# Four stacked graph layers over a dense 4096-node adjacency matrix

A Trainium2 kernel in raw Bass, and a series of changes to it. Each change is traced through the code, then its result is given.

A Python `Planner` lays out one list of steps, and every engine program walks that same list and issues the kinds of step it owns. The sync engine loads `x` and streams adjacency tiles through the nine slots of `tiles`, waiting before each reload for the readers of the old tile. The tensor engine multiplies tiles into main and chain PSUM banks and puts transposes, folds and supports in small ones. The vector engine evacuates main banks, normalises, and sums each panel's tiles in `row_acc`, which shares memory with `recips`; gpsimd takes the powers and builds diagonals, and the scalar engine takes the radial seeds and stores, while the vector engine writes the radial masks. Counting semaphores such as `products_done`, `small_done`, `rows_added` and `tile_loaded` order the engines.

## The inputs

The reference program's inputs, by name, type and shape:

~~~text
x: float32 [4096, 128]
adj: float32 [4096, 4096]
L0_gnn_W: float32 [128, 128]
L0_gnn_b: float32 [128]
L0_gnn_gamma: float32 [128]
L0_gnn_beta: float32 [128]
L1_gnn_W: float32 [128, 128]
L1_gnn_b: float32 [128]
L2_gnn_W: float32 [128, 128]
L2_gnn_B: float32 [128]
L2_gnn_mu: float32 [1]
L2_gnn_sigma: float32 [1]
L3_gnn_weight: float32 [128, 128]
L3_gnn_bias: float32 [128]
~~~

## The kernel

This version passes the check below. Parts that the changes do not touch are left out, as marked.

~~~python
import concourse.bass as bass
from concourse import mybir
from contextlib import ExitStack
P = 128
N = 4096
PANEL = 512
NP = N // PANEL
B = PANEL // P
NBLK = N // P
TILE_SLOTS = 9
S_SLOTS = 3
KEEP_GAP = 0
Y_SLOTS = 2
MAIN_BANKS, CHAIN_BANKS, SMALL_BANKS = 3, 2, 3
IN, L0, L1A, L1B, L2, L3 = "input", 0, 1, 2, 3, 4
LN_EPS = 1e-5
BN_EPS = 1e-5
DEG_EPS = 1e-6
TINY = 1e-18
CUTOFF = 0.5
SUPPORT_AT = 3
X_REST_AT = 3
BURST = 1
def kept_in_dram(i, j):
    return (i + j) % 2 == 0
STAGES = {
    IN: [(0, "norm"), (1, "scale"), (2, "transpose"), (3, "support")],
    "degree": [(1, "fold"), (5, "degree_row")],
    "batch_norm": [(0, "bn_apply"), (1, "untranspose"), (1, "norm"), (2, "scale")],
    L1A: [(2, "dense")],
    L1B: [(1, "dense"), (2, "norm"), (4, "transpose"), (5, "support")],
    L2: [(1, "untranspose"), (1, "norm")],
    L3: [(1, "dense")],
}
MAKES = {("degree", "fold"): (L0, 2), ("batch_norm", "scale"): (L1A, 1), (L1A, "dense"): (L1B, 1),
         (L1B, "support"): (L2, 1), (L2, "norm"): (L3, 2)}
def sweeps():
    up = range(NP)
    fresh_last = lambda i, rest: [*range(i - 1), *rest, *range(max(i - 1, 0), i)]
    rows = [(i, j, False, j <= i) for i in up for j in fresh_last(i, range(i + 1, NP)) + [i]]
    l0 = [(i, j, True, False) for i in up for j in range(i + 1, NP)]
    l1a = [(i, j, True, False) for j in up for i in (0, 1)] + [(1, 0, False, True)]
    l1a += [(i, j, True, j < i) for i in range(2, NP) for j in fresh_last(i, range(i, NP))]
    turn = [(1, 1), (2, 2), (0, 0), (1, 0), (2, 1), (2, 0)]
    turn += [(i, j) for i in range(3, NP) for j in fresh_last(i, [i])]
    l1b = [(NP - 1 - i, NP - 1 - j, True, j < i) for i, j in turn]
    l2 = [(i, j, True, j < i) for i, j in turn]
    l3 = [(i, j, True, False) for i in up for j in range(i, NP)]
    return [(None, L0, rows), (L0, None, l0), (L1A, L1B, l1a), (L1B, L2, l1b), (L2, L3, l2), (L3, None, l3)]
class Step:
    def __init__(self, kind, layer=None, i=0, j=0, visit=None, k=None, e=None, bank=None, bank_uses=0, bank_free=0,
                 group=None, first=False, last=False, operand=None, products=0, ready=None, stages=None,
                 norm=None, ev=None, ev_free=0, rows=None, rows_free=0, ht=None, ht_free=0, ht_e=None,
                 support=None, diag_free=0, acc_free=0, chain_count=0, main_count=0, n=None, diagonal=False, used=0,
# ... lines 55 to 71 left out
class Planner:
    def __init__(self):
        self.steps, self.visits = [], []
        self.tick = 0
        self.count = dict.fromkeys(["product", "main", "chain", "small", "norm", "first_norms", "result"], 0)
        self.readers = {"ev": [], "rows": [], "ht": []}
        self.open = []
        self.late = []
        self.made_by, self.due, self.made = {}, {}, {}
        self.silu_norms = []
        self.bursts = False
        self.groups, self.bank_user = {}, {}
        self.size = {}
    def emit(self, kind, **fields):
        self.steps.append(Step(kind, **fields))
        return self.steps[-1]
    def small(self, kind, **fields):
        e = self.count["small"]
        self.count["small"] += 1
        return self.emit(kind, e=e, bank=e % SMALL_BANKS, bank_uses=e // SMALL_BANKS, **fields)
    def take(self, buffer):
        readers = self.readers[buffer]
        readers.append(None)
        n = len(readers) - 1
        return {buffer: n, buffer + "_free": readers[n - 2] + 1 if n >= 2 else 0}
# ... lines 97 to 160 left out
    def begin(self, layer, i, start, **fields):
        panel = Step("panel", layer=layer, i=i, stages=[(start + d, w) for d, w in STAGES[layer]], **fields)
        self.open.append(panel)
        return panel
    def run_due(self):
        for panel in self.open:
            while panel.stages and panel.stages[0][0] <= self.tick:
                self.stage(panel)
        self.open = [p for p in self.open if p.stages]
        ready = [t for t in self.late if self.due.get((t[1], t[3]), 1 << 30) <= self.tick]
        kept = [t for t in self.late if t[0] <= len(self.visits) - TILE_SLOTS + 2]
        if kept or len(ready) >= (BURST if self.bursts else 1):
            for t in ready + [t for t in kept if t not in ready]:
                self.late.remove(t)
                self.product(*t, "chain")
            self.run_due()
    def take_until(self, made, what):
        while what not in made:
            self.stage(next(panel for panel in self.open if panel.stages))
    def need(self, layer, j):
        self.take_until(self.made_by, (layer, j))
    def product(self, v, layer, i, j, kind):
# ... lines 183 to 213 left out
        else:
            ev = self.take("ev")
            self.emit("main_evacuate", layer=layer, i=i, bank=g.bank, k=k,
                      chain_count=self.made.get(("partial", layer, i), 0), **ev)
            self.begin(layer, i, self.tick, ready=("main", n), **ev)
    def radial_steps(self):
        products = [s for s in self.steps if s.kind == "product"]
        keeps = [s for s in products if s.layer == L1A and kept_in_dram(s.i, s.j)]
        uses = [s for s in products if s.layer == L2]
        at = {}
        seeds, masks, freed, before = [], [], [], 0
        counts = {"masked": 0, "cleared": 0}
        slot_loads, slot_stores = [0] * S_SLOTS, [0] * S_SLOTS
        stored = {}
        def place(k, order, step):
            at.setdefault(k, []).append((order, step))
        for n, s in enumerate(keeps + uses):
            keep, slot = s.layer == L1A, n % S_SLOTS
            fields = dict(n=n, visit=s.visit, i=s.i, j=s.j)
            free = freed[n - S_SLOTS] if n >= S_SLOTS else (0, None)
            before = max(before, free[0])
            if keep or not kept_in_dram(s.i, s.j):
                m = len(masks)
                ahead = (0, 1, 2, 3) if keep else (-8, -6, -5, -3)
                seed = max(s.k + ahead[0], seeds[-1] + KEEP_GAP if keep and seeds else 0, masks[m - Y_SLOTS] if m >= Y_SLOTS else 0, seeds[-1] if seeds else 0)
                newton = max(s.k + ahead[1], seed + 1, before)
                exp = max(s.k + ahead[2], newton + 1)
                mask = max(s.k + ahead[3], exp + 1)
                seeds.append(seed)
                masks.append(mask)
                before = newton
                counts["masked"] += 1
                counts["cleared"] += s.i == s.j
                ready = ("masked", counts["masked"], counts["cleared"] if s.i == s.j else 0)
                for kind, k, order in (("radial_seed", seed, n), ("radial_newton", newton, n + 0.1),
                                       ("radial_exp", exp, n + 1.4), ("radial_mask", mask, n + 1.5)):
                    step = Step(kind, **fields)
                    step.m, step.free, step.ready = m, free[1], ready
                    place(k, order, step)
                if keep:
                    slot_stores[slot] += 1
                    step = Step("radial_store", **fields)
# ... lines 256 to 276 left out
    def tile_loads(self):
        first, last = {}, {}
        for v in self.visits:
            v.k = v.radial = v.added = 0
        for t, s in enumerate(self.steps):
            uses_tile = s.kind in ("row_add", "radial_seed", "radial_newton", "radial_mask") or s.kind == "product" and s.layer != L2
            if not uses_tile:
                continue
            v = self.visits[s.visit]
            if s.kind == "product":
                v.k = s.k + 1
            elif s.kind == "row_add":
                v.added = s.visit + (1 if s.n else 2)
            elif s.kind == "radial_mask":
                v.radial = s.ready[1]
            first.setdefault(s.visit, t)
            last[s.visit] = t
        loads, at = {}, -1
        for v in range(len(self.visits)):
            if v >= TILE_SLOTS:
                at = max(at, last.get(v - TILE_SLOTS, -1))
                if v in first:
                    assert at < first[v], ("a tile is kept too long", v)
            loads.setdefault(at, []).append(v)
        steps = [Step("load", visit=v) for v in loads.get(-1, [])]
        for t, s in enumerate(self.steps):
            steps.append(s)
            steps += [Step("load", visit=v) for v in loads.get(t, [])]
        self.steps = steps
    def run(self):
        all_sweeps = sweeps()
        for main, chain, tiles in all_sweeps:
            for i, _, m, ch in tiles:
                for key, on in ((("main", main, i), m), (("chain", chain, i), ch)):
                    self.size[key] = self.size.get(key, 0) + on
        for n, (main, chain, tiles) in enumerate(all_sweeps):
            if chain == L0:
                for i in range(NP):
                    self.begin(IN, i, i if i < 2 else NP * (i - 1) + SUPPORT_AT)
            if main == L1A:
                self.emit("layer3_degrees", e=self.made["fold", NP - 1])
                self.made["bias3"] = self.small("batch_norm").e
                for i in range(NP):
                    self.begin("batch_norm", i, self.tick + i)
                while (L1A, 0) not in self.made_by:
                    self.run_due()
                    self.tick += 1
            self.bursts = chain == L0
            self.run_due()
            for i, j, m, ch in tiles:
                v = len(self.visits)
                self.visits.append(Step("visit", i=i, j=j))
                if chain == L0:
                    self.emit("row_add", visit=v, i=i, n=v % NP, last=v % NP == NP - 1,
                              acc_free=self.made.get(("fold", i - 2), -1) + 1)
                    if j == i:
                        self.begin("degree", i, self.tick)
                if m:
                    self.product(v, main, i, j, "main")
                if ch:
                    if self.due.get((chain, j), 1 << 30) <= self.tick and not self.bursts:
                        self.product(v, chain, i, j, "chain")
                    else:
                        self.late.append((v, chain, i, j))
                if chain == L0:
                    self.tick += 1
                self.run_due()
        while self.open or self.late:
            self.tick += 1
            self.run_due()
        self.radial_steps()
        self.tile_loads()
        return self.steps, self.visits
def graph_layers_kernel(nc, x_in, adj_in, w0, b0, gamma, beta, w1, b1, w2, b2, mu, sigma, w3, b3, out):
    fp32 = mybir.dt.float32
    ACT = mybir.ActivationFunctionType
    ALU = mybir.AluOpType
    steps, visits = Planner().run()
    with ExitStack() as ctx:
        def sb(name, shape):
            return ctx.enter_context(nc.sbuf_tensor(name, shape, fp32))
        def sem(name):
            return ctx.enter_context(nc.semaphore(name))
        kept = nc.dram_tensor("kept_weights", [NP, NP, P, B, PANEL], fp32, kind="Internal").ap()
        tiles = sb("tiles", [P, TILE_SLOTS, B, PANEL])
        weights = sb("weights", [P, S_SLOTS, B, PANEL])
        recips = sb("recips", [P, Y_SLOTS, B, PANEL])
        x = sb("x", [P, NBLK, P])
        operands = [sb("operand_a", [P, NBLK, P]), sb("operand_b", [P, NBLK, P])]
        partial = sb("partial", [P, NP, PANEL])
        row_acc = recips
        degree_rows = weights[:, 0:2].rearrange("p s b n -> p (s b) n")
        operand_of = {L0: operands[1], L1A: operands[0], L1B: operands[1], L2: operands[0], L3: operands[1]}
        support0 = operands[0]
        sums_t = sb("sums_t", [P, 2, PANEL])
# ... lines 372 to 403 left out
        def psum(name):
            return ctx.enter_context(nc.psum_tensor(name, [P, PANEL], fp32))
        banks = {"main": [psum(f"main_{b}") for b in range(MAIN_BANKS)],
                 "chain": [psum(f"chain_{b}") for b in range(CHAIN_BANKS)]}
        small = [psum(f"small_{b}") for b in range(SMALL_BANKS)]
        def by_block(ap):
            return ap.rearrange("p (b n) -> p b n", b=B)
        tile_loaded = [sem(f"tile_loaded_{s}") for s in range(TILE_SLOTS)]
        x_loaded = [sem("x_loaded_first"), sem("x_loaded_rest")]
        first_consts_loaded = sem("first_consts_loaded")
        consts_loaded = sem("consts_loaded")
        zeroed = sem("zeroed")
        consts_made = sem("consts_made")
        bias3_taken = sem("bias3_taken")
        products_done = sem("products_done")
        small_done = sem("small_done")
        small_taken = [sem(f"small_taken_{b}") for b in range(SMALL_BANKS)]
        main_taken = sem("main_taken")
        chain_taken = sem("chain_taken")
        rows_added = sem("rows_added")
        blocks_added = sem("blocks_added")
        layer0_out = sem("layer0_out")
        bn_applied = sem("bn_applied")
        normed = sem("normed")
        variance_ready = sem("variance_ready")
        rstd_ready = sem("rstd_ready")
        shift_ready = sem("shift_ready")
        degree_ready = sem("degree_ready")
        operand0_ready = sem("operand0_ready")
        diag_ready = sem("diag_ready")
        degree3_in_ready = sem("degree3_in_ready")
        degree3_raw = sem("degree3_raw")
        bn_variance_ready = sem("bn_variance_ready")
# ... lines 437 to 454 left out
        CONSTS_LOADED = 16 * len(consts)
        CONSTS_MADE = 4
        def wait_loaded(engine, v):
            engine.wait_ge(tile_loaded[v % TILE_SLOTS], 16 * (v // TILE_SLOTS + 1))
        def wait_taken(engine, e):
            engine.wait_ge(small_taken[e % SMALL_BANKS], e // SMALL_BANKS + 1)
        def wait_slot_free(engine, free):
            if free is None:
                return
            if free[0] == "stored":
                engine.wait_ge(weights_stored[free[1]], 16 * free[2])
            else:
                engine.wait_ge(products_done, free[1])
        def wait_weights(engine, ready):
            if ready[0] == "loaded":
                engine.wait_ge(weights_loaded[ready[1]], 16 * ready[2])
            else:
                engine.wait_ge(weights_masked, ready[1])
                if ready[2]:
                    engine.wait_ge(diagonal_cleared, ready[2])
        block = ctx.enter_context(nc.Block())
        @block.sync
        def _(sp):
            sp.dma_start(x[:, 0:2 * B, :], x_in[:, 0:2 * B, :]).then_inc(x_loaded[0], 16)
            for s in steps:
                if s.kind == "load":
                    n, v = s.visit, visits[s.visit]
                    if n == X_REST_AT:
                        sp.dma_start(x[:, 2 * B:NBLK, :], x_in[:, 2 * B:NBLK, :]).then_inc(x_loaded[1], 16)
                    if n >= TILE_SLOTS:
                        old = visits[n - TILE_SLOTS]
                        if old.k:
                            sp.wait_ge(products_done, old.k)
                        if old.added:
                            sp.wait_ge(rows_added, old.added)
                        if old.radial:
                            sp.wait_ge(weights_masked, old.radial)
                    sp.dma_start(tiles[:, n % TILE_SLOTS, :, :], adj_in[v.i, v.j, :, :, :])\
                        .then_inc(tile_loaded[n % TILE_SLOTS], 16)
                elif s.kind == "radial_load":
                    sp.wait_ge(weights_stored[s.stored[0]], 16 * s.stored[1])
                    wait_slot_free(sp, s.free)
                    sp.dma_start(weights[:, s.n % S_SLOTS, :, :], kept[s.i, s.j, :, :, :])\
                        .then_inc(weights_loaded[s.n % S_SLOTS], 16)
        @block.gpsimd
        def _(pool):
            nc.gpsimd.memset(ident[:, :], 0.0).then_inc(zeroed, 1)
            nc.gpsimd.memset(ones[:, :], 1.0).then_inc(consts_made, 1)
            nc.gpsimd.memset(tiny[:, :], TINY).then_inc(consts_made, 1)
            nc.gpsimd.memset(minus_half[:, :], -0.5).then_inc(consts_made, 1)
            pool.wait_ge(zeroed, 1)
            nc.gpsimd.affine_select(out=ident[:, :], in_=ident[:, :], compare_op=ALU.not_equal, fill=1.0, base=0,
                                    pattern=[[-1, P]], channel_multiplier=1).then_inc(consts_made, 1)
            pool.wait_ge(consts_made, CONSTS_MADE)
            for s in steps:
                if s.kind == "norm":
                    h = s.norm % 2
                    pool.wait_ge(variance_ready, s.norm + 1)
                    nc.gpsimd.tensor_tensor(ln_rstd[:, h, :], ln_var[:, h, :], minus_half[:, 0:B], ALU.pow)\
                        .then_inc(rstd_ready, 1)
                    if s.layer in (IN, "batch_norm"):
                        pool.wait_ge(rstd_ready, s.norm + 1)
                        nc.gpsimd.tensor_tensor(ln_shift[:, h, :], ln_negmean[:, h, :], ln_rstd[:, h, :], ALU.mult)\
                            .then_inc(shift_ready, 1)
                elif s.kind == "fold":
                    blocks = slice(B * s.i, B * s.i + B)
                    wait_taken(pool, s.e)
                    nc.gpsimd.tensor_tensor(d0[:, blocks], deg_in[:, blocks], minus_half[:, 0:B], ALU.pow)\
                        .then_inc(degree_ready, 1)
                    pool.wait_ge(degree_ready, s.i + 1)
                    wait_taken(pool, s.support)
                    d = d0[:, blocks].unsqueeze(2).broadcast_to([P, B, P])
                    nc.gpsimd.tensor_tensor(operand_of[L0][:, blocks, :], support0[:, blocks, :], d, ALU.mult)\
                        .then_inc(operand0_ready, 1)
                    if s.i:
                        pool.wait_ge(small_done, s.diag_free)
                    nc.gpsimd.tensor_tensor(diag[:, :, :], ident[:, :].unsqueeze(1).broadcast_to([P, B, P]), d,
                                            ALU.mult).then_inc(diag_ready, 1)
                elif s.kind == "layer3_degrees":
                    pool.wait_ge(degree3_in_ready, 1)
                    nc.gpsimd.tensor_tensor(d3[:, :], deg3_in[:, 0, :], minus_half[:, :], ALU.pow)\
                        .then_inc(degree3_raw, 1)
                elif s.kind == "batch_norm":
                    pool.wait_ge(bn_variance_ready, 1)
                    nc.gpsimd.tensor_tensor(bn_rstd[:, :], bn_var[:, :], minus_half[:, 0:1], ALU.pow)\
                        .then_inc(bn_rstd_ready, 1)
                elif s.kind == "radial_mask" and s.i == s.j:
                    pool.wait_ge(weights_masked, s.ready[1])
                    w = weights[:, s.n % S_SLOTS, :, :]
                    nc.gpsimd.affine_select(out=w, in_=w, compare_op=ALU.not_equal, fill=0.0, base=0,
                                            pattern=[[-P, B], [1, PANEL]], channel_multiplier=-1)\
                        .then_inc(diagonal_cleared, 1)
        @block.scalar
        def _(act):
            order = [0]
            def then(ins):
                order[0] += 1
                ins.then_inc(act_order, 1)
                act.wait_ge(act_order, order[0])
# ... lines 554 to 559 left out
            for s in steps:
# ... lines 561 to 611 left out
                elif s.kind == "radial_seed":
                    y = recips[:, s.m % Y_SLOTS, :, :]
                    wait_loaded(act, s.visit)
                    if s.m >= Y_SLOTS:
                        act.wait_ge(weights_masked, s.m - Y_SLOTS + 1)
                    if s.m == 0:
                        act.wait_ge(radial_ready, 1)
# ... lines 619 to 631 left out
                elif s.kind == "radial_store":
                    wait_weights(act, s.ready)
                    act.dma_start(kept[s.i, s.j, :, :, :], weights[:, s.n % S_SLOTS, :, :])\
                        .then_inc(weights_stored[s.n % S_SLOTS], 16)
            act.wait_ge(stored[0], 16 * (NP // 2))
            act.wait_ge(stored[1], 16 * (NP // 2))
        @block.vector
        def _(dve):
            order = [0]
            def then(ins):
                order[0] += 1
                ins.then_inc(dve_order, 1)
                dve.wait_ge(dve_order, order[0])
            def over_blocks(ap):
                return ap.unsqueeze(2).broadcast_to([P, B, P])
            def layer_norm(s, to):
# ... lines 648 to 655 left out
                if s.layer in (IN, "batch_norm"):
                    if s.norm >= 2:
                        dve.wait_ge(normed, s.norm - 1)
                    then(nc.vector.tensor_scalar(ln_negmean[:, h, :], ln_mv[:, :, 0], -1.0, None, ALU.mult))
                    nc.vector.tensor_scalar(ln_var[:, h, :], ln_mv[:, :, 1], LN_EPS, None, ALU.add)\
                        .then_inc(variance_ready, 1)
                    return
                nc.vector.tensor_scalar(ln_var[:, h, :], ln_mv[:, :, 1], LN_EPS, None, ALU.add)\
                    .then_inc(variance_ready, 1)
                then(nc.vector.tensor_tensor(scratch[:, h, :, :], xs, over_blocks(ln_mv[:, :, 0]), ALU.subtract))
                dve.wait_ge(rstd_ready, s.norm + 1)
                scale = ln_rstd[:, h, :]
                if s.layer == L2:
                    then(nc.vector.tensor_tensor(ln_scale[:, :], scale, d3[:, B * s.i:B * s.i + B], ALU.mult))
                    scale = ln_scale[:, :]
                nc.vector.scalar_tensor_tensor(out=to, in0=scratch[:, h, :, :], scalar=0.0, in1=over_blocks(scale),
                                               op0=ALU.max, op1=ALU.mult).then_inc(normed, 1)
            dve.wait_ge(x_loaded[0], 16)
            dve.wait_ge(consts_made, CONSTS_MADE)
            for s in steps:
                blocks = slice(B * s.i, B * s.i + B)
                if s.kind == "row_add":
                    acc = row_acc[:, s.i % 2, :, :]
                    wait_loaded(dve, s.visit)
                    tile = tiles[:, s.visit % TILE_SLOTS, :, :]
                    if s.n == 1:
                        if s.i >= 2:
                            dve.wait_ge(small_done, s.acc_free)
                        before = tiles[:, (s.visit - 1) % TILE_SLOTS, :, :]
                        nc.vector.tensor_tensor(acc, before, tile, ALU.add).then_inc(rows_added, 2)
                    elif s.n:
                        dve.wait_ge(rows_added, s.visit)
                        nc.vector.tensor_tensor(acc, acc, tile, ALU.add).then_inc(rows_added, 1)
                    if s.last:
                        dve.wait_ge(rows_added, s.visit + 1)
                        then(nc.vector.tensor_tensor(acc[:, 0:2, :], acc[:, 0:2, :], acc[:, 2:4, :], ALU.add))
                        nc.vector.tensor_tensor(acc[:, 0, :], acc[:, 0, :], acc[:, 1, :], ALU.add)\
                            .then_inc(blocks_added, 1)
                elif s.kind == "fold":
                    dve.wait_ge(small_done, s.e + 1)
                    sums = small[s.bank][:, 0:B]
                    nc.vector.tensor_copy(row_sum[:, blocks], sums)
                    nc.vector.tensor_scalar(deg_in[:, blocks], sums, DEG_EPS, None, ALU.add)\
                        .then_inc(small_taken[s.bank], 1)
                elif s.kind == "layer3_degrees":
                    wait_taken(dve, s.e)
                    then(nc.vector.tensor_scalar(deg3_in[:, 0, :], row_sum[:, :], 1.0, None, ALU.add))
                    then(nc.vector.tensor_scalar(deg3_in[:, 1, :], deg3_in[:, 0, :], 0.0, None, ALU.is_gt))
                    nc.vector.tensor_scalar(deg3_in[:, 0, :], deg3_in[:, 0, :], 1e-30, None, ALU.max)\
                        .then_inc(degree3_in_ready, 1)
                    dve.wait_ge(degree3_raw, 1)
                    then(nc.vector.tensor_tensor(d3[:, :], d3[:, :], deg3_in[:, 1, :], ALU.mult))
                elif s.kind == "layer0_evacuate":
                    part = partial[:, s.i, :]
                    dve.wait_ge(chain_taken, s.chain_count)
                    if s.k is not None:
                        dve.wait_ge(products_done, s.k + 1)
                        nc.vector.tensor_tensor(part, banks["main"][s.bank][:, :], part, ALU.add)\
                            .then_inc(main_taken, 1)
                        dve.wait_ge(main_taken, s.i + 1)
# ... lines 716 to 718 left out
                elif s.kind == "batch_norm":
                    dve.wait_ge(layer0_out, NP)
                    then(nc.vector.bn_aggr(bn_mv[:, :], bn_stats[:, :, :].rearrange("p n s -> p (n s)")))
                    nc.vector.tensor_scalar(bn_var[:, :], bn_mv[:, 1:2], BN_EPS, None, ALU.add)\
# ... lines 723 to 729 left out
                    dve.wait_ge(small_done, s.e + 1)
                    then(nc.vector.tensor_copy(radial[:, 0:2], small[s.bank][:, P:P + 2]))
                    then(nc.vector.reciprocal(radial[:, 2:3], radial[:, 0:1]))
                    then(nc.vector.tensor_scalar(radial[:, 3:4], radial[:, 1:2], radial[:, 1:2], -2.0, ALU.mult, ALU.mult))
                    then(nc.vector.reciprocal(radial[:, 5:6], radial[:, 3:4]))
                    nc.vector.tensor_copy(radial[:, 4:5], radial[:, 5:6]).then_inc(radial_ready, 1)
                    nc.vector.tensor_copy(bias3[:, :], small[s.bank][:, 0:P]).then_inc(small_taken[s.bank], 1)
                elif s.kind == "main_evacuate":
                    dve.wait_ge(products_done, s.k + 1)
                    if s.ev_free:
                        dve.wait_ge(small_done, s.ev_free)
                    to = sums_t[:, s.ev % 2, :]
                    if s.chain_count:
                        dve.wait_ge(chain_taken, s.chain_count)
                        nc.vector.tensor_tensor(to, banks["main"][s.bank][:, :], partial[:, s.i, :], ALU.add)\
                            .then_inc(main_taken, 1)
                    else:
                        nc.vector.tensor_copy(to, banks["main"][s.bank][:, :]).then_inc(main_taken, 1)
                elif s.kind == "norm":
                    xs = x[:, blocks, :]
                    if s.norm == 2:
                        dve.wait_ge(x_loaded[1], 16)
                    if s.e is not None:
                        dve.wait_ge(small_done, s.e + 1)
                        nc.vector.tensor_tensor(xs, xs, by_block(small[s.e % SMALL_BANKS][:, :]), ALU.add)\
                            .then_inc(small_taken[s.e % SMALL_BANKS], 1)
                        wait_taken(dve, s.e)
                    if s.layer == L1B:
                        wait_taken(dve, s.silu_e)
                        then(nc.vector.tensor_tensor(xs, xs, silu[:, s.silu % 2, :, :], ALU.add))
                    if s.layer == L1B:
                        if s.rows_free:
                            dve.wait_ge(small_done, s.rows_free)
                        layer_norm(s, rows[:, s.rows % 2, :, :])
                    elif s.layer == L2:
                        layer_norm(s, operand_of[L3][:, blocks, :])
                    else:
                        layer_norm(s, None)
                elif s.kind == "dense" and s.layer == L3:
                    xs = x[:, blocks, :]
                    if s.result == 0:
                        wait_taken(dve, s.bias3)
# ... lines 772 to 790 left out
                elif s.kind == "radial_mask":
                    dve.wait_ge(exp_done, s.m + 1)
                    nc.vector.scalar_tensor_tensor(
                        out=weights[:, s.n % S_SLOTS, :, :], in0=tiles[:, s.visit % TILE_SLOTS, :, :], scalar=CUTOFF,
                        in1=recips[:, s.m % Y_SLOTS, :, :], op0=ALU.is_lt, op1=ALU.mult).then_inc(weights_masked, 1)
        @block.tensor
        def _(pe):
            def wait_operand(made_by):
                what, n = made_by
                if what == "small":
                    wait_taken(pe, n)
                elif what == "norm":
                    pe.wait_ge(normed, n + 1)
                elif what == "pool":
                    pe.wait_ge(operand0_ready, n + 1)
            def wait_sums(ready):
                what, n = ready
                if what == "main":
                    pe.wait_ge(main_taken, n + 1)
                else:
                    pe.wait_ge(bn_applied, n)
            pe.wait_ge(consts_made, CONSTS_MADE)
            pe.wait_ge(first_consts_loaded, 32)
            for s in steps:
                if s.bank_uses:
                    pe.wait_ge(small_taken[s.bank], s.bank_uses)
                if s.kind == "product":
                    if s.layer == L2:
                        wait_weights(pe, s.ready)
                        moving = weights[:, s.n % S_SLOTS, :, :]
                    else:
                        wait_loaded(pe, s.visit)
                        moving = tiles[:, s.visit % TILE_SLOTS, :, :]
                    wait_operand(s.operand)
                    if s.first and s.bank_free:
                        pe.wait_ge(main_taken if s.group == "main" else chain_taken, s.bank_free)
                    bank = banks[s.group][s.bank]
                    for b in range(B):
# ... lines 829 to 844 left out
                elif s.kind == "untranspose":
                    wait_sums(s.ready)
                    for b in range(B):
                        last = nc.tensor.transpose(small[s.bank][:, b * P:b * P + P],
                                                   sums_t[:, s.ev % 2, b * P:b * P + P], ident[:, :])
                    last.then_inc(small_done, 1)
                elif s.kind == "transpose":
                    pe.wait_ge(normed, s.norm + 1)
                    for b in range(B):
                        last = nc.tensor.transpose(small[s.bank][:, b * P:b * P + P], rows[:, s.rows % 2, b, :],
                                                   ident[:, :])
                    last.then_inc(small_done, 1)
                elif s.kind == "support":
                    wait_taken(pe, s.ht_e)
                    w = 0 if s.layer == IN else 2
                    for b in range(B):
                        to = small[s.bank][:, b * P:b * P + P]
                        nc.tensor.matmul(to, rows_t[:, s.ht % 2, b * P:b * P + P], w_sb[:, w, :],
                                         start=True, stop=False)
                        last = nc.tensor.matmul(to, ones[0:1, :], row_vec[0:1, w, :], start=False, stop=True)
                    last.then_inc(small_done, 1)
                elif s.kind == "fold":
                    pe.wait_ge(blocks_added, s.i + 1)
                    for b in range(B):
                        last = nc.tensor.matmul(small[s.bank][:, b:b + 1], row_acc[:, s.i % 2, 0, b * P:b * P + P],
                                                ones[:, 0:1], start=True, stop=True)
                    last.then_inc(small_done, 1)
                elif s.kind == "degree_row":
                    pe.wait_ge(diag_ready, s.i + 1)
                    nc.tensor.matmul(small[s.bank][:, :], ones[:, :], diag[:, :, :].rearrange("p b n -> p (b n)"),
                                     start=True, stop=True).then_inc(small_done, 1)
                elif s.kind == "batch_norm":
                    pe.wait_ge(consts_loaded, CONSTS_LOADED)
                    nc.tensor.matmul(small[s.bank][:, 0:P], ones[0:1, :], row_vec[0:1, 3, :], start=True, stop=True)
                    nc.tensor.matmul(small[s.bank][:, P:P + 2], ones[0:1, :], radial_in[0:1, :],
                                     start=True, stop=True).then_inc(small_done, 1)
_INS = ["x", "adj", "L0_gnn_W", "L0_gnn_b", "L0_gnn_gamma", "L0_gnn_beta", "L1_gnn_W", "L1_gnn_b", "L2_gnn_W",
        "L2_gnn_B", "L2_gnn_mu", "L2_gnn_sigma", "L3_gnn_weight", "L3_gnn_bias"]
_OUTS = [((4096, 128), "float32")]
def kernel(**inputs):
    import numpy as _np
    import concourse.bacc as _bacc
    from concourse import mybir as _mybir
    from concourse.bass_utils import run_bass_kernel_spmd as _run
    nc = _bacc.Bacc("TRN2", target_bir_lowering=False, num_devices=1)
    arrays, args = {}, []
    for name in _INS:
# ... lines 892 to 897 left out
        args.append(nc.dram_tensor(f"in_{name}_dram", a.shape, _mybir.dt.from_np(a.dtype), kind="ExternalInput").ap())
    for i, (shape, dtype) in enumerate(_OUTS):
        dt = _mybir.dt.from_np(_np.dtype(dtype))
        args.append(nc.dram_tensor(f"out_{i}_dram", shape, dt, kind="ExternalOutput").ap())
# ... lines 902 to 906 left out
~~~

## The check

Each version is built for the chip and then run in the instruction-level simulator with its race detector on. The run must end, and the outputs must be finite and agree with the reference within bounds. A version can fail by a data race (a PSUM bank conflict among them), a semaphore race, a deadlock, NaN or inf, wrong values, a read of memory that it has not written, or a refusal by the build. The simulator fills memory that was never written with NaN and refuses most reads of bytes that still belong to an earlier tile.

## Change 1, to the kernel above

This one passes the check and is taken as given; a later change starts from it.

~~~diff
--- before.py
+++ after.py
@@ -9,7 +9,6 @@
 NBLK = N // P
 TILE_SLOTS = 9
 S_SLOTS = 3
-KEEP_GAP = 0
 Y_SLOTS = 2
 MAIN_BANKS, CHAIN_BANKS, SMALL_BANKS = 3, 2, 3
 IN, L0, L1A, L1B, L2, L3 = "input", 0, 1, 2, 3, 4
@@ -19,7 +18,6 @@
 TINY = 1e-18
 CUTOFF = 0.5
 SUPPORT_AT = 3
-X_REST_AT = 3
 BURST = 1
 def kept_in_dram(i, j):
     return (i + j) % 2 == 0
@@ -27,7 +25,7 @@
     IN: [(0, "norm"), (1, "scale"), (2, "transpose"), (3, "support")],
     "degree": [(1, "fold"), (5, "degree_row")],
     "batch_norm": [(0, "bn_apply"), (1, "untranspose"), (1, "norm"), (2, "scale")],
-    L1A: [(2, "dense")],
+    L1A: [(1, "dense")],
     L1B: [(1, "dense"), (2, "norm"), (4, "transpose"), (5, "support")],
     L2: [(1, "untranspose"), (1, "norm")],
     L3: [(1, "dense")],
@@ -235,7 +233,7 @@
             if keep or not kept_in_dram(s.i, s.j):
                 m = len(masks)
                 ahead = (0, 1, 2, 3) if keep else (-8, -6, -5, -3)
-                seed = max(s.k + ahead[0], seeds[-1] + KEEP_GAP if keep and seeds else 0, masks[m - Y_SLOTS] if m >= Y_SLOTS else 0, seeds[-1] if seeds else 0)
+                seed = max(s.k + ahead[0], masks[m - Y_SLOTS] if m >= Y_SLOTS else 0, seeds[-1] if seeds else 0)
                 newton = max(s.k + ahead[1], seed + 1, before)
                 exp = max(s.k + ahead[2], newton + 1)
                 mask = max(s.k + ahead[3], exp + 1)
@@ -286,7 +284,7 @@
             if s.kind == "product":
                 v.k = s.k + 1
             elif s.kind == "row_add":
-                v.added = s.visit + (1 if s.n else 2)
+                v.added = s.visit + 1
             elif s.kind == "radial_mask":
                 v.radial = s.ready[1]
             first.setdefault(s.visit, t)
@@ -322,12 +320,11 @@
                     self.run_due()
                     self.tick += 1
             self.bursts = chain == L0
-            self.run_due()
             for i, j, m, ch in tiles:
                 v = len(self.visits)
                 self.visits.append(Step("visit", i=i, j=j))
                 if chain == L0:
-                    self.emit("row_add", visit=v, i=i, n=v % NP, last=v % NP == NP - 1,
+                    self.emit("row_add", visit=v, i=i, first=v % NP == 0,
                               acc_free=self.made.get(("fold", i - 2), -1) + 1)
                     if j == i:
                         self.begin("degree", i, self.tick)
@@ -475,12 +472,11 @@
         block = ctx.enter_context(nc.Block())
         @block.sync
         def _(sp):
-            sp.dma_start(x[:, 0:2 * B, :], x_in[:, 0:2 * B, :]).then_inc(x_loaded[0], 16)
+            for loaded, blocks in zip(x_loaded, (slice(0, B), slice(B, NBLK))):
+                sp.dma_start(x[:, blocks, :], x_in[:, blocks, :]).then_inc(loaded, 16)
             for s in steps:
                 if s.kind == "load":
                     n, v = s.visit, visits[s.visit]
-                    if n == X_REST_AT:
-                        sp.dma_start(x[:, 2 * B:NBLK, :], x_in[:, 2 * B:NBLK, :]).then_inc(x_loaded[1], 16)
                     if n >= TILE_SLOTS:
                         old = visits[n - TILE_SLOTS]
                         if old.k:
@@ -678,19 +674,13 @@
                     acc = row_acc[:, s.i % 2, :, :]
                     wait_loaded(dve, s.visit)
                     tile = tiles[:, s.visit % TILE_SLOTS, :, :]
-                    if s.n == 1:
+                    if s.first:
                         if s.i >= 2:
                             dve.wait_ge(small_done, s.acc_free)
-                        before = tiles[:, (s.visit - 1) % TILE_SLOTS, :, :]
-                        nc.vector.tensor_tensor(acc, before, tile, ALU.add).then_inc(rows_added, 2)
-                    elif s.n:
+                        nc.vector.tensor_copy(acc, tile).then_inc(rows_added, 1)
+                    else:
                         dve.wait_ge(rows_added, s.visit)
                         nc.vector.tensor_tensor(acc, acc, tile, ALU.add).then_inc(rows_added, 1)
-                    if s.last:
-                        dve.wait_ge(rows_added, s.visit + 1)
-                        then(nc.vector.tensor_tensor(acc[:, 0:2, :], acc[:, 0:2, :], acc[:, 2:4, :], ALU.add))
-                        nc.vector.tensor_tensor(acc[:, 0, :], acc[:, 0, :], acc[:, 1, :], ALU.add)\
-                            .then_inc(blocks_added, 1)
                 elif s.kind == "fold":
                     dve.wait_ge(small_done, s.e + 1)
                     sums = small[s.bank][:, 0:B]
@@ -747,7 +737,7 @@
                         nc.vector.tensor_copy(to, banks["main"][s.bank][:, :]).then_inc(main_taken, 1)
                 elif s.kind == "norm":
                     xs = x[:, blocks, :]
-                    if s.norm == 2:
+                    if s.norm == 1:
                         dve.wait_ge(x_loaded[1], 16)
                     if s.e is not None:
                         dve.wait_ge(small_done, s.e + 1)
@@ -864,10 +854,12 @@
                         last = nc.tensor.matmul(to, ones[0:1, :], row_vec[0:1, w, :], start=False, stop=True)
                     last.then_inc(small_done, 1)
                 elif s.kind == "fold":
-                    pe.wait_ge(blocks_added, s.i + 1)
+                    pe.wait_ge(rows_added, NP * (s.i + 1))
                     for b in range(B):
-                        last = nc.tensor.matmul(small[s.bank][:, b:b + 1], row_acc[:, s.i % 2, 0, b * P:b * P + P],
-                                                ones[:, 0:1], start=True, stop=True)
+                        for c in range(B):
+                            last = nc.tensor.matmul(small[s.bank][:, b:b + 1],
+                                                    row_acc[:, s.i % 2, c, b * P:b * P + P], ones[:, 0:1],
+                                                    start=c == 0, stop=c == B - 1)
                     last.then_inc(small_done, 1)
                 elif s.kind == "degree_row":
                     pe.wait_ge(diag_ready, s.i + 1)
~~~

## Change 2, on top of change 1

This one passes the check and is taken as given; a later change starts from it.

~~~diff
--- before.py
+++ after.py
@@ -418,7 +418,6 @@
         main_taken = sem("main_taken")
         chain_taken = sem("chain_taken")
         rows_added = sem("rows_added")
-        blocks_added = sem("blocks_added")
         layer0_out = sem("layer0_out")
         bn_applied = sem("bn_applied")
         normed = sem("normed")
~~~

## Change 3, on top of change 2

~~~diff
--- before.py
+++ after.py
@@ -320,11 +320,12 @@
                     self.run_due()
                     self.tick += 1
             self.bursts = chain == L0
+            self.run_due()
             for i, j, m, ch in tiles:
                 v = len(self.visits)
                 self.visits.append(Step("visit", i=i, j=j))
                 if chain == L0:
-                    self.emit("row_add", visit=v, i=i, first=v % NP == 0,
+                    self.emit("row_add", visit=v, i=i, n=v % NP, last=v % NP == NP - 1,
                               acc_free=self.made.get(("fold", i - 2), -1) + 1)
                     if j == i:
                         self.begin("degree", i, self.tick)
~~~

The change calls `run_due` once before each sweep's tiles and builds `row_add` steps with `n` and `last` in place of `first`. Two things are to be checked: whether the vector engine's `s.first` branch still initialises `acc` at the start of every panel, and whether the stages that the added `run_due` emits come after the steps whose results they wait for.

In the version it starts from, the vector engine copies the tile into `acc` under `if s.first:` and otherwise executes `tensor_tensor(acc, acc, tile, ALU.add)`. `Step` defaults to `first=False`, and the new `emit` passes `n` and `last` but not `first`. All 64 `row_add` steps therefore take the `else` branch. At visit 0 the wait is `rows_added >= 0`, which holds at once, and the add reads `row_acc[:, 0]`. Since `row_acc = recips`, and the radial steps touch `recips` only after `radial_ready`, which comes with `batch_norm`, no earlier instruction has written those bytes. The first add reads uninitialised `recips`.

Panel 1 would do the same with the other half, and from panel 2 the adds would continue on old sums without the `acc_free` wait; visit 0 comes before both. A chip would sum onto leftover bytes.

The added `run_due` takes stages whose tick has come, from panels already opened, and late products that are due or whose tile must go. At tick 0 that is panel 0's `norm`, which reads blocks 0 to 3 behind the wait for `x_loaded[0]`; the kernel above makes the same call before every sweep and passes, so the second place holds.

Verdict: it reads memory that it has not written, or goes out of bounds.

Result: the version read memory that it had not written, or went out of bounds.

~~~text
RuntimeError: Attempt to read data for sbuf tensor recips (id: 8) accessed memory that's uninitialized
~~~

## Change 4, to the kernel above

~~~diff
--- before.py
+++ after.py
@@ -324,6 +324,8 @@
             self.bursts = chain == L0
             self.run_due()
             for i, j, m, ch in tiles:
+                if (main, i, j) == (L0, 2, 3):
+                    self.emit("layer3_degrees", e=self.made["fold", NP - 1])
                 v = len(self.visits)
                 self.visits.append(Step("visit", i=i, j=j))
                 if chain == L0:
@@ -348,7 +350,7 @@
         self.tile_loads()
         return self.steps, self.visits
 def graph_layers_kernel(nc, x_in, adj_in, w0, b0, gamma, beta, w1, b1, w2, b2, mu, sigma, w3, b3, out):
-    fp32 = mybir.dt.float32
+    fp32, bf16 = mybir.dt.float32, mybir.dt.bfloat16
     ACT = mybir.ActivationFunctionType
     ALU = mybir.AluOpType
     steps, visits = Planner().run()
~~~

The change emits a `layer3_degrees` step before tile (2, 3) of the `L0` sweep, beside the existing one, and adds an unused name `bf16`. Two things are to be checked: whether the waits on `degree3_in_ready` and `degree3_raw` order every execution of that step's accesses to `deg3_in` and `d3`, and whether `self.made["fold", NP - 1]` is set by that tile.

The list now holds two `layer3_degrees` steps, and both the vector engine and gpsimd execute each of them. In the first, the vector engine raises `degree3_in_ready` to 1; gpsimd passes `pool.wait_ge(degree3_in_ready, 1)`, writes `d3` with `ALU.pow` and raises `degree3_raw` to 1. No printed line lowers either count, and the second step waits for the same 1. The last input `norm` is due at tick 51 and the last `fold` at tick 99, both ahead of these steps, so gpsimd's next instruction is the second `pow`, whose wait is already met.

The gpsimd program never waits on `degree3_raw`, so nothing holds the second write of `d3` until the first has completed. This pair collides first: the vector engine's in-place multiply of `d3`, also unordered with the second `pow`, must itself wait for the first `pow`, and its second round on `deg3_in` stands behind the rest of the sweep.

Panel 7's "degree" stages begin at tick 98, so its `fold` is emitted at tick 99, before the `L0` sweep, and the key exists. `bf16` is never used.

Verdict: it fails with a data race.

Result: the version failed with a data race.

~~~text
RaceCondition: Single-core race (core 0)
WRITE(d3) without proper synchronization with prior op WRITE(d3) which is Pool instruction #51, but this WRITE is only synchronized with Pool instructions through #50.
Prior Instruction I-862 :  PL TensorTensor wait:S[degree3_in_ready]>=1 out=[dt.float32@d3_set:[[32, 128], [1, 32]]] in=[dt.float32@deg3_in_set:[[64, 128], [1, 32]], dt.float32@minus_half_set:[[32, 128], [1, 32]]] op=AluOpType.pow  update:S[degree3_raw]++1
Current Instruction I-864 :  PL TensorTensor wait:S[degree3_in_ready]>=1 out=[dt.float32@d3_set:[[32, 128], [1, 32]]] in=[dt.float32@deg3_in_set:[[64, 128], [1, 32]], dt.float32@minus_half_set:[[32, 128], [1, 32]]] op=AluOpType.pow  update:S[degree3_raw]++1
~~~

## Change 5, to the kernel above

~~~diff
--- before.py
+++ after.py
@@ -286,7 +286,7 @@
             if s.kind == "product":
                 v.k = s.k + 1
             elif s.kind == "row_add":
-                v.added = s.visit + (1 if s.n else 2)
+                v.added = s.visit + 1
             elif s.kind == "radial_mask":
                 v.radial = s.ready[1]
             first.setdefault(s.visit, t)
~~~

The change sets `v.added` to `s.visit + 1` for every `row_add`, including a panel's first, which previously used `s.visit + 2`. Two things are to be checked: whether `rows_added` can reach that value only after the `s.n == 1` add has read `before`, and whether each load that waits on it is placed where the vector engine can reach that add without the tile being loaded.

At a panel's first visit, `v = 8 * i`, the vector engine only waits for the tile. The tile is read at the next visit, where `s.n == 1` adds `before` and `tile` and executes `.then_inc(rows_added, 2)`; the six later adds give 1 each. A panel contributes 8, so the count stands at `8 * i` before that add and at `8 * i + 2` after it. It never rests at `8 * i + 1`, so waiting for `v + 1` passes at the same event as waiting for `v + 2`: the completion of the add that read `before`.

`tile_loads` places loads in ascending order, and tile `v + 9` is the one that waits on visit `v`. The add it waits for needs tiles `v` and `v + 1`, both issued earlier by the sync engine. From panel 2 on it also needs `small_done` for the `fold` of panel `i - 2`, an earlier step. Every vector step ahead of that add uses visits up to `v + 1`, so none needs tile `v + 9`. The blocked sync engine holds back tile `v + 9` and what follows it in the list, none of which the add needs, and the add goes ahead.

Verdict: it passes the check.

Result: the version passed the check.
